# A change to a kernel

A Trainium2 kernel in raw Bass. Each change is traced through the code before it is run; then its result is given, and at the end why.

## The inputs

The reference program's inputs, by name, type and shape:

~~~text
L0_attn_a_x: float32 [2, 1024, 128]
L0_attn_a_w_attn: float32 [128, 384]
L0_attn_a_w_proj: float32 [128, 128]
L0_attn_a_lambda_q1: float32 [4]
L0_attn_a_lambda_q2: float32 [4]
L0_attn_a_lambda_k1: float32 [4]
L0_attn_a_lambda_k2: float32 [4]
L0_attn_a_gamma: float32 [8]
L0_attn_b_Wq: float32 [128, 1024]
L0_attn_b_bq: float32 [1024]
L0_attn_b_Wk: float32 [128, 1024]
L0_attn_b_bk: float32 [1024]
L0_attn_b_Wv: float32 [128, 1024]
L0_attn_b_bv: float32 [1024]
L0_attn_b_Wo: float32 [1024, 128]
L0_attn_b_bo: float32 [128]
L0_ffn_W: float32 [128, 128]
L0_ffn_Wp: float32 [32, 128]
L0_ffn_bp: float32 [32]
L0_ffn_sim: float32 [32, 4]
L0_ffn_temp: float32 [1]
L0_ffn_Wd0: float32 [1, 128]
L0_ffn_Wu0: float32 [128, 1]
L0_ffn_Wd1: float32 [2, 128]
L0_ffn_Wu1: float32 [128, 2]
L0_ffn_Wd2: float32 [4, 128]
L0_ffn_Wu2: float32 [128, 4]
L0_ffn_Wd3: float32 [8, 128]
L0_ffn_Wu3: float32 [128, 8]
~~~

## The kernel

This version passes the check below. Parts that the changes do not touch are left out, as marked.

~~~python
from contextlib import ExitStack
import concourse.bass as bass
from concourse import mybir
F32 = mybir.dt.float32
BF16 = mybir.dt.bfloat16
ALU = mybir.AluOpType
ACT = mybir.ActivationFunctionType
X = mybir.AxisListType.X
P = 128
D = 128
BATCH = 2
T = 1024
NT = T // P
TILES = BATCH * NT
# ... lines 15 to 18 left out
A_HD = 4
A_V = 8
GROUPS = 8
TERM_Q = (0, 0, 1, 0, 1, 2)
TERM_K = (0, 1, 0, 2, 1, 0)
M_ROW = len(TERM_Q) * A_HD
H = 16
C = 64
HID = H * C
QKV = 4 * HID
# ... lines 29 to 32 left out
FT = 4
class Count:
    def __init__(self, sem, per, first=0):
        self.sem, self.per, self.first, self.n = sem, per, first, 0
    def at(self, it, k):
        return it * self.per + (self.first + k)
    def next(self, it):
        self.n += 1
# ... lines 41 to 53 stand in the diff
        ps_t = ctx.enter_context(nc.psum_tensor("a1_ps_t", [P, 2, FT * P], F32))
        ps_qk = ctx.enter_context(nc.psum_tensor("a1_ps_qk", [P, 2, 2, FT * P], F32))
        ps_v = ctx.enter_context(nc.psum_tensor("a1_ps_v", [P, FT * P], F32))
        ps_n = ctx.enter_context(nc.psum_tensor("a1_ps_n", [PROJ, E], F32))
        x_loaded = sem("x_loaded")
        first_loaded = sem("first_loaded")
        loaded = sem("loaded")
        filled = sem("filled")
# ... lines 62 to 67 left out
        qkv_taken = sem("qkv_taken", 3 * S)
# ... lines 69 to 75 left out
        piece = lambda s: slice(s * FT, (s + 1) * FT)
        cols = lambda s: slice(s * FT * P, (s + 1) * FT * P)
        first = ("ident", "w_attn")
        rest = [name for name in loads if name not in first]
        @block.sync
        def _(sp):
            sp.dma_start(x_all[:], a["x"]).then_inc(x_loaded.sem, 16)
            for name in rest[0::2]:
                sp.dma_start(k[name][:], a[name]).then_inc(loaded.sem, 16)
            sp.wait_ge(loaded.sem, 16 * len(rest))
        def parts(eng_ns, eng, step, rows, i, s):
            left = qk[:, i, cols(s)]
            for part in range(3):
                dst = rows[:, part, cols(s)]
                eng_ns.tensor_copy(dst, left).then_inc(step.sem, 1)
                eng.wait_ge(step.sem, step.next(0))
                if part < 2:
                    eng_ns.tensor_tensor(left, left, dst, ALU.subtract).then_inc(step.sem, 1)
                    eng.wait_ge(step.sem, step.next(0))
# ... lines 95 to 100 stand in the diff
            for s in range(S):
                nc.vector.tensor_tensor(xn[:, piece(s)], xn[:, piece(s)],
                                        st[:, 3, piece(s)].unsqueeze(2).broadcast_to([P, FT, D]), ALU.mult).then_inc(xn_ready.sem, 1)
            dve.wait_ge(loaded.sem, 16 * len(rest))
            lams = k["lams"]
            nc.vector.tensor_tensor(k["tmp"][:, 0:2, :], lams[:, 0:4:2, :], lams[:, 1:4:2, :], ALU.mult).then_inc(const_step.sem, 1)
            dve.wait_ge(const_step.sem, const_step.next(0))
            nc.vector.tensor_reduce(lams[:, 2, 0:2], k["tmp"][:, 0:2, :], X, ALU.add).then_inc(const_step.sem, 1)
            dve.wait_ge(const_step.sem, const_step.next(0))
            nc.vector.tensor_scalar(t32[:, 4, 0:1], k["temp"][:], CLAMP_MAX, None, ALU.min).then_inc(const_step.sem, 1)
            dve.wait_ge(const_step.sem, const_step.next(0))
            nc.vector.tensor_tensor(t32[:, 0, :], k["sim"][:], k["sim"][:], ALU.mult).then_inc(const_step.sem, 1)
            dve.wait_ge(const_step.sem, const_step.next(0))
            for s in range(S):
                dve.wait_ge(qkv_taken.sem, 3 * s + 1)
                parts(nc.vector, dve, q_step, rows_q, 0, s)
            dve.wait_ge(norm_psum.sem, 1)
            nc.vector.tensor_copy(t32[:, 1, :], ps_n[:]).then_inc(const_step.sem, 1)
            dve.wait_ge(const_step.sem, const_step.next(0))
            dve.wait_ge(norm_ready.sem, 1)
            nc.vector.tensor_scalar(t32[:, 3, :], t32[:, 2, :], 1e-12, None, ALU.max).then_inc(const_step.sem, 1)
            dve.wait_ge(const_step.sem, const_step.next(0))
            nc.vector.reciprocal(t32[:, 5, :], t32[:, 3, :]).then_inc(const_step.sem, 1)
            dve.wait_ge(const_step.sem, const_step.next(0))
            nc.vector.tensor_tensor(t32[:, 0, :], k["sim"][:], t32[:, 5, :], ALU.mult).then_inc(const_step.sem, 1)
            dve.wait_ge(const_step.sem, const_step.next(0))
            dve.wait_ge(exps_done.sem, 2)
            nc.vector.tensor_scalar(k["simn"][:], t32[:, 0, :], t32[:, 4, 1:2], None, ALU.mult).then_inc(const_step.sem, 1)
            dve.wait_ge(const_step.sem, const_step.next(0))
            nc.vector.tensor_tensor(k["tmp"][:, 3, 0:1], lams[:, 0, 0:1], lams[:, 0, 1:2], ALU.subtract).then_inc(const_step.sem, 1)
            dve.wait_ge(const_step.sem, const_step.next(0))
            nc.vector.tensor_scalar(k["lam"][:], k["tmp"][:, 3, 0:1], LAMBDA_INIT, None, ALU.add).then_inc(const_step.sem, 1)
            dve.wait_ge(const_step.sem, const_step.next(0))
            nc.vector.tensor_scalar(k["gamma8"][:], k["gamma"][:], 1.0 - LAMBDA_INIT, None, ALU.mult).then_inc(const_step.sem, 1)
            dve.wait_ge(const_step.sem, const_step.next(0))
            const_step.check()
        @block.gpsimd
        def _(pool):
# ... lines 139 to 144 stand in the diff
            for s in range(S):
                pool.wait_ge(qkv_taken.sem, 3 * s + 2)
                parts(nc.gpsimd, pool, k_step, rows_k, 1, s)
            pool.wait_ge(const_step.sem, 5)
            nc.gpsimd.tensor_tensor(t32[:, 2, :], t32[:, 1, :], k["ph"][0:PROJ, 0:E], ALU.pow).then_inc(norm_ready.sem, 1)
        @block.scalar
        def _(act):
            for name in first:
                act.dma_start(k[name][:], a[name]).then_inc(first_loaded.sem, 16)
            for name in rest[1::2]:
                act.dma_start(k[name][:], a[name]).then_inc(loaded.sem, 16)
            def copy_xnT(s):
# ... lines 157 to 162 stand in the diff
                act.wait_ge(qkv_psum.sem, 3 * s + 1)
                nc.scalar.activation(qk[:, 0, cols(s)], ps_qk[:, s % 2, 0], ACT.Copy, scale=1.0 / A_HD).then_inc(qkv_taken.sem, 1)
# ... lines 165 to 171 stand in the diff
        @block.tensor
        def _(pe):
            def turn(s):
                pe.wait_ge(xn_ready.sem, s + 1)
                if s >= 2:
                    pe.wait_ge(xnT_ready.sem, s - 1)
                for n in range(FT):
                    last = nc.tensor.transpose(ps_t[:, s % 2, n * P:(n + 1) * P], xn[:, s * FT + n, :], k["ident"][:])
                last.then_inc(xnT_psum.sem, 1)
            pe.wait_ge(first_loaded.sem, 16 * len(first))
            turn(0)
            for s in range(S):
# ... lines 184 to 186 left out
                for i in range(2):
                    if s >= 2:
                        pe.wait_ge(qkv_taken.sem, 3 * (s - 2) + i + 1)
                    nc.tensor.matmul(ps_qk[:, s % 2, i], k["w_attn"][:, i * D:(i + 1) * D], xnT[:, cols(s)],
                                     start=True, stop=True).then_inc(qkv_psum.sem, 1)
                if s >= 1:
                    pe.wait_ge(qkv_taken.sem, 3 * s)
# ... lines 194 to 197 left out
            pe.wait_ge(filled.sem, 3)
            pe.wait_ge(const_step.sem, 4)
            nc.tensor.matmul(ps_n[:], k["ones32"][:], t32[:, 0, :], start=True, stop=True).then_inc(norm_psum.sem, 1)
def layernorm_statistics(nc, dve, step, x, xn, sq, st, it):
    n = xn.shape[1]
    step.n = 0
    nc.vector.tensor_reduce(st[:, 0, :], x, X, ALU.add).then_inc(step.sem, 1)
    dve.wait_ge(step.sem, step.next(it))
    nc.vector.scalar_tensor_tensor(xn[:], st[:, 0, :].unsqueeze(2).broadcast_to([P, n, D]), -1.0 / D, x,
                                   ALU.mult, ALU.add).then_inc(step.sem, 1)
    dve.wait_ge(step.sem, step.next(it))
    nc.vector.tensor_tensor(sq[:], xn[:], xn[:], ALU.mult).then_inc(step.sem, 1)
    dve.wait_ge(step.sem, step.next(it))
# ... lines 211 to 273 stand in the diff
                pool.wait_ge(bias_step.sem, bias_step.next(0))
                if part < 2:
# ... lines 276 to 459 stand in the diff
    with ExitStack() as ctx:
        sb = lambda n, s, d=F32: ctx.enter_context(nc.sbuf_tensor("a3_" + n, s, d))
        sem = lambda n, per: Count(ctx.enter_context(nc.semaphore("a3_" + n)), per)
        sq = sb("sq", [P, TILES * HV, A_V])
        ms = sb("ms", [P, 4, TILES * HV])
        nrm = sb("nrm", [P, TILES * HV, A_V])
        nT = sb("nT", [P, TILES * P])
        ps_t = ctx.enter_context(nc.psum_tensor("a3_ps_t", [P, TILES * P], F32))
        ps_o = ctx.enter_context(nc.psum_tensor("a3_ps_o", [P, TILES, D], F32))
        stat_step = sem("stat_step", 4)
        root_ready = sem("root_ready", 1)
        scaled = sem("scaled", 2 * S)
# ... lines 472 to 476 left out
        piece = lambda s: slice(s * FT, (s + 1) * FT)
        heads = lambda s: slice(s * FT * HV, (s + 1) * FT * HV)
        cols = lambda s: slice(s * FT * P, (s + 1) * FT * P)
        @block.vector
        def _(dve):
            a = att[:].rearrange("p n (h c) -> p (n h) c", c=A_V)
            nc.vector.tensor_tensor(sq[:], a, a, ALU.mult).then_inc(stat_step.sem, 1)
            dve.wait_ge(stat_step.sem, 1)
            nc.vector.tensor_reduce(ms[:, 0, :], sq[:], X, ALU.add).then_inc(stat_step.sem, 1)
            dve.wait_ge(stat_step.sem, 2)
            nc.vector.tensor_scalar(ms[:, 1, :], ms[:, 0, :], 1.0 / A_V, EPS, ALU.mult, ALU.add).then_inc(stat_step.sem, 1)
            dve.wait_ge(root_ready.sem, 1)
            nc.vector.reciprocal(ms[:, 3, :], ms[:, 2, :]).then_inc(stat_step.sem, 1)
            dve.wait_ge(stat_step.sem, 4)
            for s in range(S):
                nc.vector.tensor_tensor(nrm[:, heads(s)], a[:, heads(s)],
                                        ms[:, 3, heads(s)].unsqueeze(2).broadcast_to([P, FT * HV, A_V]), ALU.mult).then_inc(scaled.sem, 1)
                dve.wait_ge(scaled.sem, 2 * s + 1)
                nc.vector.tensor_tensor(nrm[:, heads(s)], nrm[:, heads(s)],
                                        gamma8[:].unsqueeze(1).broadcast_to([P, FT * HV, A_V]), ALU.mult).then_inc(scaled.sem, 1)
            for s in range(S):
                dve.wait_ge(o_psum.sem, s + 1)
                nc.vector.tensor_tensor(x_all[:, piece(s)], ps_o[:, piece(s)], x_all[:, piece(s)], ALU.add).then_inc(added.sem, 1)
            dve.wait_ge(added.sem, S)
        @block.scalar
        def _(act):
            act.wait_ge(stat_step.sem, 3)
            nc.scalar.activation(ms[:, 2, :], ms[:, 1, :], ACT.Sqrt).then_inc(root_ready.sem, 1)
            for s in range(S):
                act.wait_ge(nT_psum.sem, s + 1)
                nc.scalar.copy(nT[:, cols(s)], ps_t[:, cols(s)]).then_inc(nT_ready.sem, 1)
        @block.tensor
        def _(pe):
            for s in range(S):
                pe.wait_ge(scaled.sem, 2 * s + 2)
# ... lines 512 to 520 left out
def phase_f(nc, tag, x_all, k, out_dram):
    S = TILES // FT
    with ExitStack() as ctx:
        sb = lambda n, s, d=F32: ctx.enter_context(nc.sbuf_tensor(f"{tag}_{n}", s, d))
        sem = lambda n, per: Count(ctx.enter_context(nc.semaphore(f"{tag}_{n}")), per)
        xn = sb("xn", [P, TILES, D])
        sq = sb("sq", [P, TILES, D])
# ... lines 528 to 552 left out
        exp_done = sem("exp_done", 1)
# ... lines 554 to 560 left out
        piece = lambda s: slice(s * FT, (s + 1) * FT)
# ... lines 562 to 640 left out
                    last = nc.tensor.transpose(ps_a[:, tile(n)], xn[:, n, :], k["ident"][:])
# ... lines 642 to 658 left out
                    last = nc.tensor.transpose(ps_a[0:E * R_PAD, tile(n)], down[:, n].rearrange("p e r -> p (e r)"), k["ident"][:])
# ... lines 660 to 672 left out
def phase_b(nc, x_all, k):
    ROWS = 4
    FIRST = C // 2
    CH = ([(0, j, FIRST) for j in range(0, FIRST, ROWS)] + [(0, j, C - j) for j in range(FIRST, C, ROWS)]
          + [(1, j, FIRST - j) for j in range(0, FIRST, ROWS)])
    N = len(CH)
# ... lines 679 to 681 left out
    IB = P // H
    Q_BANK, T_BANK, V_BANK, ACC_BANK = 0, 1, 2, 4
# ... lines 684 to 688 left out
    with ExitStack() as ctx:
        sb = lambda n, s, d=F32: ctx.enter_context(nc.sbuf_tensor("b_" + n, s, d))
        sem = lambda n, per: Count(ctx.enter_context(nc.semaphore("b_" + n)), per)
# ... lines 692 to 703 left out
        sq = p_ring[:, 1].rearrange("p (n d) -> p n d", n=TILES)
        ps = ctx.enter_context(nc.psum_tensor("b_ps", [P, 8, 512], F32))
# ... lines 706 to 721 left out
        exp_done = sem("exp_done", N)
# ... lines 723 to 735 left out
        def chunk(ring, c):
            half, j0, n = CH[c]
# ... lines 738 to 745 left out
        def values(c):
            j0 = CH[c][1]
            bank, j = V_BANK + j0 // FIRST, j0 % FIRST
            return ps[:, bank, j * H:(j + ROWS) * H].rearrange("p (j h) -> p j h", h=H)
        @block.vector
        def _(dve):
            def multiply(it, buf, c, first):
                half, j0, n = CH[c]
# ... lines 754 to 767 left out
            def maxima(it, half, last=False):
                q = ps[:, Q_BANK].rearrange("p (i h) -> p i h", h=H)
                t = ps[:, T_BANK].rearrange("p (i h) -> p i h", h=H)
                back = slice(C - 1, C - 1 - FIRST, -1) if half == 0 else slice(FIRST - 1, None, -1)
                at = lambda r: r[:].rearrange("p (h c) -> p c h", h=H)[:, back, :]
                dve.wait_ge(q_psum.sem, q_psum.at(it, half + 1))
                dve.wait_ge(scan_done.sem, scan_done.at(it, 4))
                if half == 1 and not last:
                    dve.wait_ge(key_taken.sem, key_taken.at(it + 1, 2))
                nc.vector.tensor_tensor(m[:, half], q, at(kmax), ALU.mult).then_inc(m_step.sem, 1)
                nc.vector.tensor_tensor(t, q, at(kmin), ALU.mult).then_inc(m_step.sem, 1)
                dve.wait_ge(m_step.sem, m_step.at(it, 3 * half + 2))
                nc.vector.tensor_tensor(m[:, half], t, m[:, half], ALU.max).then_inc(m_step.sem, 1)
# ... lines 781 to 816 left out
            for s in range(TILES // FT):
                piece = slice(s * FT, (s + 1) * FT)
# ... lines 819 to 834 left out
        def _(pool):
            def shift(it, c):
                half = CH[c][0]
# ... lines 838 to 875 left out
        def _(pe):
# ... lines 877 to 896 left out
            def vals(it, buf, part):
                linear(V_BANK + part, buf, 2, part).then_inc(v_psum.sem, 1)
            def add_up(ring, bank, c):
                half, j0, n = CH[c]
                rows = chunk(ring, c)
                for r in reversed(range(ROWS)) if n == ROWS else range(ROWS):
                    j = j0 + r
                    valid = min(FIRST, C - FIRST * half - j)
                    for b in range(0, valid, IB):
                        hi = min(valid, b + IB)
                        width = (hi - b) * H
# ... lines 908 to 918 left out
            def tile(it, buf, first, last):
                for c in range(N):
                    half = CH[c][0]
                    if c in BEGIN and not first:
                        pe.wait_ge(finish_step.sem, finish_step.at(it - 1, 2 * half + 2))
                    pe.wait_ge(exp_done.sem, exp_done.at(it, c + 1))
                    add_up(p_ring, ACC_BANK + 2 * half + 1, c).then_inc(p_summed.sem, 1)
# ... lines 926 to 946 left out
                    add_up(ev_ring, ACC_BANK + 2 * half, c).then_inc(ev_summed.sem, 1)
# ... lines 948 to 950 left out
                    last = nc.tensor.transpose(ps[:, ACC_BANK + s, n * P:(n + 1) * P], xn[:, s * FT + n, :], k["ident"][:])
# ... lines 952 to 963 left out
def build(nc, a, out):
    with ExitStack() as ctx, ExitStack() as ctx_a:
        sb = lambda n, s, d=F32: ctx.enter_context(nc.sbuf_tensor(n, s, d))
        sb_a = lambda n, s, d=F32: ctx_a.enter_context(nc.sbuf_tensor(n, s, d))
        x_all = sb("x_all", [P, TILES, D])
        k = {}
        for name, shape, dt in (
            ("ident", [P, P], F32), ("wT", [P, D], F32), ("wpT", [P, PROJ], F32), ("wdT", [P, E * R_PAD], F32),
            ("wu", [E * R_PAD, D], F32), ("bp", [PROJ, 1], F32), ("sim", [PROJ, E], F32), ("temp", [PROJ, 1], F32),
            ("rank4", [P, E], F32), ("wqkv", [P, 4, HID], F32), ("bo", [P, D], F32), ("wo", [P, HID // P, D], F32),
            ("reset_max", [P, HID // 2], BF16), ("reset_min", [P, HID // 2], BF16),
        ):
            k[name] = sb("k_" + name, shape, dt)
        loads = list(k)
        for name, shape in (("pw", [P, 64]), ("ph", [P, 64]), ("ones32", [PROJ, PROJ]), ("simn", [PROJ, E]), ("lam", [P, 1]),
                            ("gamma8", [P, A_V]), ("tmp", [P, 4, A_HD])):
            k[name] = sb("k_" + name, shape)
        k["ones3"] = sb("ones3", [3, P], BF16)
        k["bias3"] = sb("bias3", [3, 4, HID], BF16)
# ... lines 983 to 999 stand in the diff
        phase_b(nc, x_all, k)
        phase_f(nc, "f2", x_all, k, out)
def kernel(**inputs):
    import ml_dtypes
    import numpy as np
    import concourse.bacc as bacc
    from concourse.bass_utils import run_bass_kernel_spmd as run
    i = {n: np.asarray(v) for n, v in inputs.items()}
    A, B, F = "L0_attn_a_", "L0_attn_b_", "L0_ffn_"
    bf = ml_dtypes.bfloat16
    rows = lambda v, n=P: np.ascontiguousarray(np.broadcast_to(v, (n,) + v.shape))
    x = i[A + "x"]
    column = np.arange(HID).reshape(H, C)
    by_query = column[:, ::-1].T.reshape(HID)
    by_key = column.T.reshape(HID)
    arrays = {
        "x": x, "w_attn": i[A + "w_attn"], "w_proj": i[A + "w_proj"],
        "lams": rows(np.stack([i[A + "lambda_q1"], i[A + "lambda_k1"], i[A + "lambda_q2"], i[A + "lambda_k2"]])),
        "gamma": rows(i[A + "gamma"]),
# ... lines 1019 to 1025 stand in the diff
    wd = np.zeros((E, R_PAD, D), np.float32)
    wu = np.zeros((E, R_PAD, D), np.float32)
    for e in range(E):
        d, u = i[F + f"Wd{e}"], i[F + f"Wu{e}"]
        wd[e, :d.shape[0]] = d
        wu[e, :u.shape[1]] = u.T
    arrays["wdT"] = wd.reshape(E * R_PAD, D).T
    arrays["wu"] = wu.reshape(E * R_PAD, D)
    arrays["ident"] = np.eye(P, dtype=np.float32)
    arrays["ident_b"] = np.eye(P, dtype=np.float32).astype(bf)
# ... lines 1036 to 1052 stand in the diff
    arrays["reset_min"] = rows(np.where(first, BIG, -BIG).astype(bf))
    nc = bacc.Bacc("TRN2", target_bir_lowering=False, num_devices=1)
    feeds, args = {}, {}
    for name, v in arrays.items():
        v = np.ascontiguousarray(v)
        feeds[f"in_{name}"] = v
        args[name] = nc.dram_tensor(f"in_{name}", v.shape, mybir.dt.from_np(v.dtype), kind="ExternalInput").ap()
    args["x"] = args["x"].rearrange("b (n p) d -> p (b n) d", p=P)
    out = nc.dram_tensor("out", x.shape, F32, kind="ExternalOutput").ap()
# ... lines 1062 to 1064 left out
~~~

## The check

Each version is built for the chip and then run in the instruction-level simulator with its race detector on. The run must end, and the outputs must be finite and agree with the reference within bounds. A version can fail by a data race, a semaphore race, a deadlock, NaN or inf, wrong values, a read of memory that it has not written, or a refusal by the build. The simulator fills memory that was never written with NaN and refuses most reads of bytes that still belong to an earlier tile. The race detector takes semaphore waits and drains, with what follows from them, as order. Queue order serves between TensorE's matmuls and transposes, except in the row-tile case below; on another engine it does not order a compute instruction's write after an earlier compute instruction's read, whatever the distance. It also counts as data races, when nothing orders them, two engines on one PSUM bank and 32-partition quadrant, reads included; two matmuls from different row tiles of one tiling mode into one bank and quadrant; and two Pool instructions in which different Q7 cores both read or both write the same 16 partitions, the cores being counted from each operand's start partition. A wait on an engine's compute instruction covers its earlier compute instructions. Most reads of SBUF or PSUM bytes last written under another tensor's name are refused, padding included.

## Change 1, to the kernel above

~~~diff
--- before.py
+++ after.py
@@ -41,13 +41,12 @@
         return self.at(it, self.n)
     def check(self):
         assert self.n == self.per, (self.sem, self.n, self.per)
-def phase_a1(nc, a, loads, x_all, k, t32, rows_q, rows_k, v_nat):
+def phase_a1(nc, a, loads, x_all, k, t32, rows_q, rows_k, rq, rk, v1, sq):
     S = TILES // FT
     with ExitStack() as ctx:
         sb = lambda n, s, d=F32: ctx.enter_context(nc.sbuf_tensor("a1_" + n, s, d))
         sem = lambda n, per=0: Count(ctx.enter_context(nc.semaphore("a1_" + n)), per)
         xn = sb("xn", [P, TILES, D])
-        sq = sb("sq", [P, TILES, D])
         st = sb("st", [P, 4, TILES])
         xnT = sb("xnT", [P, TILES * P])
         qk = sb("qk", [P, 2, TILES * P])
@@ -95,6 +94,7 @@
         @block.vector
         def _(dve):
             nc.vector.memset(k["ones3"][:], 1.0)
+            nc.vector.memset(rq[:], 0.0)
             dve.wait_ge(x_loaded.sem, 16)
             layernorm_statistics(nc, dve, stat_step, x_all[:], xn, sq, st, 0)
             dve.wait_ge(rstd_ready.sem, 1)
@@ -139,6 +139,10 @@
             nc.gpsimd.memset(k["pw"][:], -0.5).then_inc(filled.sem, 1)
             nc.gpsimd.memset(k["ph"][:], 0.5).then_inc(filled.sem, 1)
             nc.gpsimd.memset(k["ones32"][:], 1.0).then_inc(filled.sem, 1)
+            nc.gpsimd.memset(v1[:], 0.0).then_inc(filled.sem, 1)
+            pool.wait_ge(filled.sem, 4)
+            nc.gpsimd.memset(v1[:, :, :, A_V:A_V + 1], 1.0).then_inc(filled.sem, 1)
+            nc.gpsimd.memset(rk[:], 1.0).then_inc(filled.sem, 1)
             pool.wait_ge(filled.sem, 3)
             pool.wait_ge(stat_step.sem, 5)
             nc.gpsimd.tensor_tensor(st[:, 3, :], st[:, 2, :], k["pw"][:, 0:TILES], ALU.pow).then_inc(rstd_ready.sem, 1)
@@ -157,6 +161,7 @@
                 act.wait_ge(xnT_psum.sem, s + 1)
                 nc.scalar.copy(xnT[:, cols(s)], ps_t[:, s % 2]).then_inc(xnT_ready.sem, 1)
             copy_xnT(0)
+            act.wait_ge(filled.sem, 5)
             for s in range(S):
                 if s + 1 < S:
                     copy_xnT(s + 1)
@@ -165,7 +170,7 @@
                 act.wait_ge(qkv_psum.sem, 3 * s + 2)
                 nc.scalar.copy(qk[:, 1, cols(s)], ps_qk[:, s % 2, 1]).then_inc(qkv_taken.sem, 1)
                 act.wait_ge(qkv_psum.sem, 3 * s + 3)
-                nc.scalar.copy(v_nat[:, piece(s)], ps_v[:].rearrange("p (n d) -> p n d", n=FT)).then_inc(qkv_taken.sem, 1)
+                nc.scalar.copy(v1[:, piece(s), :, 0:A_V], ps_v[:].rearrange("p (n v c) -> p n v c", n=FT, c=A_V)).then_inc(qkv_taken.sem, 1)
             act.wait_ge(const_step.sem, 3)
             nc.scalar.activation(k["lams"][:, 0, 0:2], k["lams"][:, 2, 0:2], ACT.Exp).then_inc(exps_done.sem, 1)
             nc.scalar.activation(t32[:, 4, 1:2], t32[:, 4, 0:1], ACT.Exp).then_inc(exps_done.sem, 1)
@@ -211,63 +216,82 @@
     nc.vector.tensor_reduce(st[:, 1, :], sq[:], X, ALU.add).then_inc(step.sem, 1)
     dve.wait_ge(step.sem, step.next(it))
     nc.vector.tensor_scalar(st[:, 2, :], st[:, 1, :], 1.0 / D, EPS, ALU.mult, ALU.add).then_inc(step.sem, 1)
-def phase_a2(nc, rows_q, rows_k, v_nat, att, k):
+def phase_a2(nc, rows_q, rows_k, rq, rk, v1, att, k):
     JOBS = BATCH * GROUPS
     with ExitStack() as ctx:
         sb = lambda n, s, d=F32: ctx.enter_context(nc.sbuf_tensor("a2_" + n, s, d))
-        sem = lambda n, per, first=0: Count(ctx.enter_context(nc.semaphore("a2_" + n)), per, first)
-        rq = sb("rq", [P, 2, T], BF16)
-        rk = sb("rk", [P, 2, T], BF16)
-        v1 = sb("v1", [P, NT, 2, 32])
-        negm = sb("negm", [P, NT, 4])
+        sem = lambda n, per=1: Count(ctx.enter_context(nc.semaphore("a2_" + n)), per)
+        negm = sb("negm", [P, 2, NT, 4])
         mrows = sb("mrows", [P, NT, P], BF16)
-        ex = sb("ex", [P, 2 * 4, T])
+        ex = sb("ex", [P, 3, 4, 512])
         o_sb = sb("o_sb", [P, T])
         rd = sb("rd", [P, NT, 4])
-        oh = sb("oh", [P, NT, 4, A_V])
-        turned = sb("turned", [P, NT, P])
-        bias_parts = sb("bias_parts", [1, 3, QKV], BF16)
+        oh = sb("oh", [P, NT * 2, 2, A_V])
+        bias_parts = sb("bias_parts", [P, 3, QKV // P], BF16)
         ps = ctx.enter_context(nc.psum_tensor("a2_ps", [P, 8, 512], F32))
-        ready = sem("ready", 3)
+        units = [(t, hh) for t in range(4) for hh in ((0, 1), (2, 3))] + [(t, (hh,)) for t in range(4, NT) for hh in range(4)]
+        groups = [(0, sbk) for sbk in range(4)] + [(1, sbk) for sbk in range(NT)]
+        U, G = len(units), len(groups)
+        STEPS = 4 * G
+        ST_SLOTS, ST_BANK, O_BANK, ITEM_BANK = 3, 0, 3, 4
+        EARLY, EARLY_ROWS, TURN_ITEM = 5, 3, 6
+        ready = sem("ready")
         scaled = sem("scaled", 2)
         bias_step = sem("bias_step", 5)
         bias_moved = ctx.enter_context(nc.semaphore("a2_bias_moved"))
-        units = [(t, (0, 1, 2, 3)) for t in range(4)] + [(t, hh) for t in range(4, NT) for hh in ((0, 1), (2, 3))]
-        steps = [(sbk, hh) for sbk in range(NT) for hh in range(4)]
-        Q_BANK, K_BANK, MAX_BANK, TURN_BANK, O_BANK = 4, 0, 0, 4, 6
-        rows_psum = sem("rows_psum", 3)
-        rows_sb = sem("rows_sb", 2)
-        sc_psum = sem("sc_psum", len(units))
-        max_done = sem("max_done", len(units))
-        max_step = sem("max_step", 5)
-        max_added = sem("max_added", 1)
-        v1_ready = sem("v1_ready", 1)
-        st_psum = sem("st_psum", len(steps))
-        exp_done = sem("exp_done", len(steps))
-        av_done = sem("av_done", len(steps))
-        o_copied = sem("o_copied", 1, 1)
-        oT_psum = sem("oT_psum", 1)
-        turned_ready = sem("turned_ready", 1)
-        out_step = sem("out_step", 7, 8)
+        spread = [ctx.enter_context(nc.semaphore(f"a2_spread{g}")) for g in range(GROUPS)]
+        SPREAD = 16 * 2 * 4 * len(TERM_Q)
+        item_psum = sem("item_psum")
+        item_taken = sem("item_taken")
+        split_step = sem("split_step", 5)
+        rows_added = sem("rows_added")
+        st_psum = sem("st_psum", STEPS)
+        exp_done = sem("exp_done", STEPS)
+        values_done = sem("values_done", G)
+        o_copied = sem("o_copied", 2)
+        divided = sem("divided", 2)
+        out_step = sem("out_step", 2)
         block = ctx.enter_context(nc.Block())
-        def base(u):
-            return 4 * ((u + 1) % 2)
-        def pair(bank):
-            return ps[:, bank:bank + 2, :].rearrange("p a b -> p (a b)")
-        def all_jobs(eng, job):
-            with eng.Fori(0, GROUPS - 1) as g:
-                job(g, 0, 2 * g, (g, 1, 2 * g + 1))
-                job(g, 1, 2 * g + 1, (g + 1, 0, 2 * g + 2))
-            job(GROUPS - 1, 0, JOBS - 2, (GROUPS - 1, 1, JOBS - 1))
-            job(GROUPS - 1, 1, JOBS - 1, None)
+        def items(n):
+            later = [("max", n + 1, u) for u in range(0 if n < 0 else EARLY, U) if n + 1 < JOBS]
+            if n >= 1:
+                later.insert(min(TURN_ITEM, len(later)), ("turn", n - 1, 0))
+            early = [("max", n + 2, u) for u in range(EARLY) if n + 2 < JOBS]
+            if n + 1 < JOBS:
+                early.insert(min(EARLY_ROWS, len(early)), ("rows", n + 1, 0))
+            return later + early
+        ITEMS = [item for n in range(-1, JOBS) for item in items(n)] + [("turn", JOBS - 1, 0)]
+        number = {item: i for i, item in enumerate(ITEMS)}
+        def item_banks(i):
+            return ps[:, ITEM_BANK + 2 * (i % 2):ITEM_BANK + 2 * (i % 2) + 2, :].rearrange("p a b -> p (a b)")
+        def queries_of(half, sbk):
+            lo = max(512 * half, sbk * P)
+            return lo, 512 * half + 512
         @block.gpsimd
         def _(pool):
+            def split(n):
+                pool.wait_ge(item_taken.sem, number[("max", n, U - 1)] + 1)
+                if n >= 1:
+                    pool.wait_ge(item_psum.sem, number[("rows", n - 1, 0)] + 1)
+                dst = mrows[:].rearrange("p n (h r) -> p n h r", h=4)
+                for part in range(3):
+                    rows = dst[:, :, :, M_ROW + part]
+                    nc.gpsimd.tensor_copy(rows, negm[:, n % 2]).then_inc(split_step.sem, 1)
+                    pool.wait_ge(split_step.sem, split_step.at(n, 2 * part + 1))
+                    if part < 2:
+                        nc.gpsimd.tensor_tensor(negm[:, n % 2], negm[:, n % 2], rows, ALU.subtract).then_inc(split_step.sem, 1)
+                        pool.wait_ge(split_step.sem, split_step.at(n, 2 * part + 2))
+            def combine(n):
+                g, b = n // BATCH, n % BATCH
+                pool.wait_ge(divided.sem, divided.at(n, 2))
+                nc.gpsimd.tensor_scalar(oh[:, :, 1, :], oh[:, :, 1, :], k["lam"][:], None, ALU.mult).then_inc(out_step.sem, 1)
+                pool.wait_ge(out_step.sem, out_step.at(n, 1))
+                dst = att[:, b * NT:(b + 1) * NT, g * 2 * A_V:(g + 1) * 2 * A_V].rearrange("p n (v c) -> p n v c", v=2)
+                heads = oh[:].rearrange("p (n v) s c -> p n v s c", n=NT)
+                nc.gpsimd.tensor_tensor(dst, heads[:, :, :, 0, :], heads[:, :, :, 1, :], ALU.subtract).then_inc(out_step.sem, 1)
             nc.gpsimd.memset(mrows[:], 0.0).then_inc(ready.sem, 1)
-            nc.gpsimd.memset(o_sb[:], 0.0).then_inc(ready.sem, 1)
-            nc.gpsimd.memset(v1[:, :, :, A_V + 1:], 0.0)
-            nc.gpsimd.memset(v1[:, :, :, A_V:A_V + 1], 1.0).then_inc(ready.sem, 1)
             nc.gpsimd.tensor_scalar(k["wqkv"][:, 0, :], k["wqkv"][:, 0, :], 0.125, None, ALU.mult).then_inc(scaled.sem, 1)
-            nc.gpsimd.tensor_scalar(k["bias"][:, 0:HID], k["bias"][:, 0:HID], 0.125, None, ALU.mult).then_inc(scaled.sem, 1)
+            nc.gpsimd.tensor_scalar(k["bias"][0:HID // 32, :], k["bias"][0:HID // 32, :], 0.125, None, ALU.mult).then_inc(scaled.sem, 1)
             pool.wait_ge(scaled.sem, 2)
             for part in range(3):
                 nc.gpsimd.tensor_copy(bias_parts[:, part, :], k["bias"][:]).then_inc(bias_step.sem, 1)
@@ -276,184 +300,185 @@
                     nc.gpsimd.tensor_tensor(k["bias"][:], k["bias"][:], bias_parts[:, part, :],
                                             ALU.subtract).then_inc(bias_step.sem, 1)
                     pool.wait_ge(bias_step.sem, bias_step.next(0))
+            pool.wait_ge(ready.sem, 1)
+            split(0)
+            for n in range(JOBS):
+                if n >= 1:
+                    combine(n - 1)
+                if n + 1 < JOBS:
+                    split(n + 1)
+            combine(JOBS - 1)
+            pool.wait_ge(out_step.sem, out_step.at(JOBS - 1, 2))
         @block.sync
         def _(sp):
+            def spread_rows(g):
+                for h in range(4):
+                    src = slice((4 * g + h) * A_HD, (4 * g + h + 1) * A_HD)
+                    for t in range(len(TERM_Q)):
+                        dst = slice(32 * h + t * A_HD, 32 * h + (t + 1) * A_HD)
+                        sp.dma_start(rq[dst, g], rows_q[src, TERM_Q[t]]).then_inc(spread[g], 16)
+                        sp.dma_start(rk[dst, g], rows_k[src, TERM_K[t]]).then_inc(spread[g], 16)
+            spread_rows(0)
             sp.wait_ge(bias_step.sem, 5)
             for part in range(3):
                 sp.dma_start(k["bias3"][part:part + 1].rearrange("p i c -> p (i c)"), bias_parts[:, part, :]).then_inc(bias_moved, 16)
+            for g in range(1, GROUPS):
+                spread_rows(g)
             sp.wait_ge(bias_moved, 48)
         @block.tensor
         def _(pe):
-            pe.wait_ge(ready.sem, 3)
-            def spread(g, b, it, sel, rows, bank):
-                for half in range(2):
-                    for part in range(3):
-                        last = nc.tensor.matmul(ps[:, bank + half, :], sel[:, part, bass.ds(g * P, P)],
-                                                rows[:, part, b * T + half * 512:b * T + half * 512 + 512],
-                                                start=part == 0, stop=part == 2)
-                last.then_inc(rows_psum.sem, 1)
-            def maxima_scores(b, it):
-                pe.wait_ge(rows_sb.sem, rows_sb.at(it, 2))
-                for u, (t, heads) in enumerate(units):
-                    if u >= 2:
-                        pe.wait_ge(max_done.sem, max_done.at(it, u - 1))
-                    n = (t + 1) * P
-                    banks = {hh: base(u) + i * (4 // len(heads)) for i, hh in enumerate(heads)}
-                    for c in range(0, n, 512):
-                        w = min(512, n - c)
-                        for hh in heads:
-                            r = slice(32 * hh, 32 * hh + 32)
-                            nc.tensor.matmul(ps[:, banks[hh] + c // 512, 0:w], rq[r, b, t * P:(t + 1) * P], rk[r, b, c:c + w],
-                                             start=True, stop=c + w < n)
-                    c = t * P
-                    for hh in heads:
-                        last = nc.tensor.matmul(ps[:, banks[hh] + c // 512, c % 512:c % 512 + P], k["ident_b"][:], k["mask"][:],
-                                                start=False, stop=True)
-                    last.then_inc(sc_psum.sem, 1)
-            def turn(it):
-                pe.wait_ge(o_copied.sem, o_copied.at(it, 0))
-                if not (isinstance(it, int) and it == JOBS):
-                    pe.wait_ge(max_done.sem, max_done.at(it, len(units) - 1))
+            def maximum_scores(n, u):
+                i = number[("max", n, u)]
+                g, b = n // BATCH, n % BATCH
+                t, heads = units[u]
+                if u == 0 and b == 0:
+                    pe.wait_ge(spread[g], SPREAD)
+                if i >= 2:
+                    pe.wait_ge(item_taken.sem, i - 1)
+                dst = item_banks(i)
+                width = (t + 1) * P
+                for at, hh in enumerate(heads):
+                    r = slice(32 * hh, 32 * hh + 32)
+                    for c in range(0, width, 512):
+                        w = min(512, width - c)
+                        nc.tensor.matmul(dst[:, 512 * at + c:512 * at + c + w], rq[r, g, b, t * P:(t + 1) * P], rk[r, g, b, c:c + w],
+                                         start=True, stop=c + w < width)
+                for at, hh in enumerate(heads):
+                    c = 512 * at + t * P
+                    last = nc.tensor.matmul(dst[:, c:c + P], k["ident_b"][:], k["mask"][:], start=False, stop=True)
+                last.then_inc(item_psum.sem, 1)
+            def maximum_rows(n):
+                i = number[("rows", n, 0)]
+                pe.wait_ge(item_taken.sem, i - 1)
+                pe.wait_ge(split_step.sem, split_step.at(n, 5))
                 for t in range(NT):
-                    last = nc.tensor.transpose(ps[:, TURN_BANK + t // 4, t % 4 * P:(t % 4 + 1) * P], o_sb[:, t * P:(t + 1) * P],
-                                               k["ident"][:])
-                last.then_inc(oT_psum.sem, 1)
-            def maxima_rows(it):
-                pe.wait_ge(max_step.sem, max_step.at(it, 5))
+                    last = nc.tensor.matmul(item_banks(i)[:, t * P:(t + 1) * P], mrows[:, t, :], k["ident_b"][:], start=True, stop=True)
+                last.then_inc(item_psum.sem, 1)
+            def turn(n):
+                i = number[("turn", n, 0)]
+                pe.wait_ge(item_taken.sem, i - 1)
+                pe.wait_ge(o_copied.sem, o_copied.at(n, 2))
                 for t in range(NT):
-                    last = nc.tensor.matmul(ps[:, MAX_BANK + t // 4, t % 4 * P:(t % 4 + 1) * P], mrows[:, t, :], k["ident_b"][:],
-                                            start=True, stop=True)
-                last.then_inc(rows_psum.sem, 1)
-            def scores(b, it, n):
-                sbk, hh = steps[n]
-                if n == 0:
-                    pe.wait_ge(max_added.sem, max_added.at(it, 1))
-                if n >= 3:
-                    pe.wait_ge(exp_done.sem, exp_done.at(it, n - 2))
+                    last = nc.tensor.transpose(item_banks(i)[:, t * P:(t + 1) * P], o_sb[:, t * P:(t + 1) * P], k["ident"][:])
+                last.then_inc(item_psum.sem, 1)
+            def item(kind, n, u):
+                if kind == "max":
+                    maximum_scores(n, u)
+                elif kind == "rows":
+                    maximum_rows(n)
+                else:
+                    turn(n)
+            def scores(n, at, hh):
+                g, b = n // BATCH, n % BATCH
+                half, sbk = groups[at]
+                s = STEPS * n + 4 * at + hh
+                if at == 0 and hh == 0:
+                    pe.wait_ge(rows_added.sem, n + 1)
+                if s >= ST_SLOTS:
+                    pe.wait_ge(exp_done.sem, s - ST_SLOTS + 1)
                 r = slice(32 * hh, 32 * hh + 32)
-                width = T - sbk * P
-                bank = 2 * (n % 3)
-                for c in range(0, width, 512):
-                    w = min(512, width - c)
-                    last = nc.tensor.matmul(ps[:, bank + c // 512, 0:w], rk[r, b, sbk * P:(sbk + 1) * P],
-                                            rq[r, b, sbk * P + c:sbk * P + c + w], start=True, stop=c > 0)
-                    if c == 0:
-                        last = nc.tensor.matmul(ps[:, bank, 0:P], k["ident_b"][:], k["mask_t"][:], start=False, stop=True)
+                lo, hi = queries_of(half, sbk)
+                diagonal = lo == sbk * P
+                dst = ps[:, ST_BANK + s % ST_SLOTS]
+                last = nc.tensor.matmul(dst[:, 0:hi - lo], rk[r, g, b, sbk * P:(sbk + 1) * P], rq[r, g, b, lo:hi],
+                                        start=True, stop=not diagonal)
+                if diagonal:
+                    last = nc.tensor.matmul(dst[:, 0:P], k["ident_b"][:], k["mask_t"][:], start=False, stop=True)
                 last.then_inc(st_psum.sem, 1)
-            def values(it, sbk):
-                if sbk == 0:
-                    pe.wait_ge(v1_ready.sem, v1_ready.at(it, 1))
-                pe.wait_ge(exp_done.sem, exp_done.at(it, 4 * sbk + 4))
-                t0 = sbk * P
-                for lo, hi in ((0, 512), (512, T)):
-                    lo = max(lo, t0)
-                    if lo < hi:
-                        for hh in range(4):
-                            last = nc.tensor.matmul(ps[32 * hh:32 * hh + 32, O_BANK + lo // 512, lo % 512:(hi - 1) % 512 + 1],
-                                                    v1[:, sbk, hh // 2, :], ex[:, 4 * (sbk % 2) + hh, lo - t0:hi - t0],
-                                                    start=sbk == 0, stop=sbk == (3 if hi == 512 else NT - 1))
-                            if hi == T:
-                                last.then_inc(av_done.sem, 1)
-            def job(g, b, it, following):
-                maxima_scores(b, it)
-                maxima_rows(it)
-                turn(it)
-                for n in range(len(steps)):
-                    if 2 * (n % 3) == TURN_BANK and n < 3:
-                        pe.wait_ge(turned_ready.sem, turned_ready.at(it, 1))
-                    scores(b, it, n)
-                    if n >= 4 and n % 4 == 3:
-                        values(it, n // 4 - 1)
-                values(it, NT - 1)
-                if following:
-                    spread(*following, k["sel_q"], rows_q, Q_BANK)
-                    spread(*following, k["sel_k"], rows_k, K_BANK)
-            spread(0, 0, 0, k["sel_q"], rows_q, Q_BANK)
-            spread(0, 0, 0, k["sel_k"], rows_k, K_BANK)
-            assert base(len(units) - 1) != TURN_BANK == base(len(units) - 2)
-            all_jobs(pe, job)
-            turn(JOBS)
+            def values(n, at):
+                g, b = n // BATCH, n % BATCH
+                half, sbk = groups[at]
+                pe.wait_ge(exp_done.sem, exp_done.at(n, 4 * at + 4))
+                if sbk == 0 and (n >= 1 or half == 1):
+                    pe.wait_ge(o_copied.sem, 2 * n + half)
+                lo, hi = queries_of(half, sbk)
+                for hh in range(4):
+                    last = nc.tensor.matmul(ps[32 * hh:32 * hh + 32, O_BANK, lo - 512 * half:512],
+                                            v1[:, b * NT + sbk, 2 * g + hh // 2, :], ex[:, (G * n + at) % 3, hh, 0:hi - lo],
+                                            start=sbk == 0, stop=sbk == (3 if half == 0 else NT - 1))
+                last.then_inc(values_done.sem, 1)
+            pe.wait_ge(ready.sem, 1)
+            for kind, job, u in items(-1):
+                item(kind, job, u)
+            for n in range(JOBS):
+                todo = items(n)
+                given = 0
+                for at in range(G):
+                    for hh in range(4):
+                        scores(n, at, hh)
+                        while given * STEPS < (4 * at + hh + 1) * len(todo) and given < len(todo):
+                            item(*todo[given])
+                            given += 1
+                    if at >= 1:
+                        values(n, at - 1)
+                    elif n >= 1:
+                        values(n - 1, G - 1)
+            values(JOBS - 1, G - 1)
+            turn(JOBS - 1)
         @block.scalar
         def _(act):
-            def rows(b, it):
-                act.wait_ge(rows_psum.sem, rows_psum.at(it, 1))
-                nc.scalar.copy(rq[:, b, :], pair(Q_BANK)).then_inc(rows_sb.sem, 1)
-                act.wait_ge(rows_psum.sem, rows_psum.at(it, 2))
-                nc.scalar.activation(rk[:, b, :], pair(K_BANK), ACT.Identity, bias=k["one_rows"][:]).then_inc(rows_sb.sem, 1)
-            def take_turned(it):
-                act.wait_ge(oT_psum.sem, oT_psum.at(it, 1))
-                act.wait_ge(out_step.sem, out_step.at(it - 1, 0))
-                nc.scalar.copy(turned[:].rearrange("p n c -> p (n c)"), pair(TURN_BANK)).then_inc(turned_ready.sem, 1)
-            def job(g, b, it, following):
-                for n, (sbk, hh) in enumerate(steps):
-                    act.wait_ge(st_psum.sem, st_psum.at(it, n + 1))
-                    if n >= 8:
-                        act.wait_ge(av_done.sem, av_done.at(it, n - 7))
-                    width = T - sbk * P
-                    nc.scalar.activation(ex[:, n % 8, 0:width], pair(2 * (n % 3))[:, 0:width], ACT.Exp).then_inc(exp_done.sem, 1)
-                    if n == 0:
-                        take_turned(it)
-                act.wait_ge(av_done.sem, av_done.at(it, len(steps)))
-                nc.scalar.copy(o_sb[:], pair(O_BANK)).then_inc(o_copied.sem, 1)
-                if following:
-                    rows(*following[1:])
-            act.sem_inc(o_copied.sem, 1)
-            rows(0, 0)
-            all_jobs(act, job)
-            take_turned(JOBS)
+            def copy_o(n, half):
+                act.wait_ge(values_done.sem, values_done.at(n, 4 if half == 0 else G))
+                if n >= 1:
+                    act.wait_ge(item_psum.sem, number[("turn", n - 1, 0)] + 1)
+                nc.scalar.copy(o_sb[:, 512 * half:512 * half + 512], ps[:, O_BANK]).then_inc(o_copied.sem, 1)
+            for n in range(JOBS):
+                for at, (half, sbk) in enumerate(groups):
+                    for hh in range(4):
+                        s = STEPS * n + 4 * at + hh
+                        act.wait_ge(st_psum.sem, s + 1)
+                        if G * n + at >= 3 and hh == 0:
+                            act.wait_ge(values_done.sem, G * n + at - 2)
+                        lo, hi = queries_of(half, sbk)
+                        nc.scalar.activation(ex[:, (G * n + at) % 3, hh, 0:hi - lo], ps[:, ST_BANK + s % ST_SLOTS, 0:hi - lo],
+                                             ACT.Exp).then_inc(exp_done.sem, 1)
+                    if at == 0 and n >= 1:
+                        copy_o(n - 1, 1)
+                    if at == 4:
+                        copy_o(n, 0)
+            copy_o(JOBS - 1, 1)
         @block.vector
         def _(dve):
-            dve.wait_ge(ready.sem, 3)
-            dve.sem_inc(out_step.sem, out_step.first)
-            def maxima(g, b, it, first=False):
-                if not first:
-                    dve.wait_ge(av_done.sem, av_done.at(it, 0))
-                nc.vector.tensor_copy(
-                    v1[:, :, :, 0:A_V],
-                    v_nat[:, b * NT:(b + 1) * NT, bass.ds(g * 2 * A_V, 2 * A_V)].rearrange("p n (v c) -> p n v c", v=2)
-                ).then_inc(v1_ready.sem, 1)
-                for u, (t, heads) in enumerate(units):
-                    dve.wait_ge(sc_psum.sem, sc_psum.at(it, u + 1))
-                    n = (t + 1) * P
-                    src = ps[:, base(u):base(u) + 4, :].rearrange("p (h a) c -> p h (a c)", h=len(heads))[:, :, 0:n]
-                    nc.vector.tensor_reduce(negm[:, t, heads[0]:heads[-1] + 1], src, X, ALU.max, negate=True).then_inc(max_done.sem, 1)
-                dve.wait_ge(max_done.sem, max_done.at(it, len(units)))
-                max_step.n = 0
-                for part in range(3):
-                    dst = mrows[:].rearrange("p n (h r) -> p n h r", h=4)[:, :, :, M_ROW + part]
-                    nc.vector.tensor_copy(dst, negm[:]).then_inc(max_step.sem, 1)
-                    dve.wait_ge(max_step.sem, max_step.next(it))
-                    if part < 2:
-                        nc.vector.tensor_tensor(negm[:], negm[:], dst, ALU.subtract).then_inc(max_step.sem, 1)
-                        dve.wait_ge(max_step.sem, max_step.next(it))
-                max_step.check()
-                dve.wait_ge(rows_psum.sem, rows_psum.at(it, 3))
-                nc.vector.tensor_tensor(rq[:, b, :], rq[:, b, :], pair(MAX_BANK), ALU.add).then_inc(max_added.sem, 1)
-            def normalise(g, b, it):
-                dve.wait_ge(turned_ready.sem, turned_ready.at(it + 1, 1))
-                out_step.n = 0
-                o4 = turned[:].rearrange("p n (h c) -> p n h c", h=4)
-                nc.vector.reciprocal(rd[:], o4[:, :, :, A_V]).then_inc(out_step.sem, 1)
-                dve.wait_ge(out_step.sem, out_step.next(it))
-                sub1 = rd[:].rearrange("p n (v s) -> p n v s", s=2)[:, :, :, 1]
-                nc.vector.tensor_scalar(sub1, sub1, k["lam"][:], None, ALU.mult).then_inc(out_step.sem, 1)
-                dve.wait_ge(out_step.sem, out_step.next(it))
-                for n in range(0, NT, 2):
-                    nc.vector.tensor_tensor(oh[:, n:n + 2], o4[:, n:n + 2, :, 0:A_V],
-                                            rd[:, n:n + 2].unsqueeze(3).broadcast_to([P, 2, 4, A_V]),
-                                            ALU.mult).then_inc(out_step.sem, 1)
-                    dve.wait_ge(out_step.sem, out_step.next(it))
-                oh5 = oh[:].rearrange("p n (v s) c -> p n v s c", s=2)
-                dst = att[:, b * NT:(b + 1) * NT, bass.ds(g * 2 * A_V, 2 * A_V)].rearrange("p n (v c) -> p n v c", v=2)
-                nc.vector.tensor_tensor(dst, oh5[:, :, :, 0, :], oh5[:, :, :, 1, :], ALU.subtract).then_inc(out_step.sem, 1)
-                dve.wait_ge(out_step.sem, out_step.next(it))
-                out_step.check()
-            def job(g, b, it, following):
-                if following:
-                    maxima(*following)
-                normalise(g, b, it)
-            maxima(0, 0, 0, True)
-            all_jobs(dve, job)
+            def maximum(n, u):
+                i = number[("max", n, u)]
+                t, heads = units[u]
+                dve.wait_ge(item_psum.sem, i + 1)
+                if u == 0 and n >= 2:
+                    dve.wait_ge(split_step.sem, split_step.at(n - 2, 5))
+                src = item_banks(i).rearrange("p (h c) -> p h c", h=len(heads))[:, :, 0:(t + 1) * P]
+                nc.vector.tensor_reduce(negm[:, n % 2, t, heads[0]:heads[-1] + 1], src, X, ALU.max,
+                                        negate=True).then_inc(item_taken.sem, 1)
+            def add_rows(n):
+                g, b = n // BATCH, n % BATCH
+                i = number[("rows", n, 0)]
+                dve.wait_ge(item_psum.sem, i + 1)
+                nc.vector.tensor_tensor(rq[:, g, b, :], rq[:, g, b, :], item_banks(i), ALU.add).then_inc(item_taken.sem, 1)
+                dve.wait_ge(item_taken.sem, i + 1)
+                dve.sem_inc(rows_added.sem, 1)
+            def divide(n):
+                i = number[("turn", n, 0)]
+                dve.wait_ge(item_psum.sem, i + 1)
+                if n >= 1:
+                    dve.wait_ge(out_step.sem, out_step.at(n - 1, 2))
+                o = item_banks(i).rearrange("p (a c) -> p a c", c=32)
+                d = rd[:].rearrange("p n h -> p (n h)")
+                nc.vector.reciprocal(d, o[:, :, A_V]).then_inc(divided.sem, 1)
+                dve.wait_ge(divided.sem, divided.at(n, 1))
+                nc.vector.tensor_tensor(oh[:].rearrange("p n s c -> p (n s) c"), o[:, :, 0:A_V],
+                                        d.unsqueeze(2).broadcast_to([P, NT * 4, A_V]), ALU.mult).then_inc(divided.sem, 1)
+                dve.wait_ge(divided.sem, divided.at(n, 2))
+                dve.sem_inc(item_taken.sem, 1)
+            def item(kind, n, u):
+                if kind == "max":
+                    maximum(n, u)
+                elif kind == "rows":
+                    add_rows(n)
+                else:
+                    divide(n)
+            for n in range(-1, JOBS):
+                for kind, job, u in items(n):
+                    item(kind, job, u)
+            divide(JOBS - 1)
 def phase_a3(nc, x_all, att, w_proj, ident, gamma8):
     S = TILES // FT
     HV = D // A_V
@@ -983,17 +1008,19 @@
         t32 = sb("t32", [PROJ, 6, E])
         for name, shape, dt in (
             ("w_attn", [P, 3 * D], F32), ("w_proj", [P, D], F32), ("ident_b", [P, P], BF16), ("mask", [P, P], BF16),
-            ("mask_t", [P, P], BF16), ("sel_q", [P, 3, GROUPS * P], BF16), ("sel_k", [P, 3, GROUPS * P], BF16),
-            ("one_rows", [P, 1], F32), ("bias", [1, QKV], F32), ("lams", [P, 4, A_HD], F32), ("gamma", [P, A_V], F32),
+            ("mask_t", [P, P], BF16),
+            ("bias", [P, QKV // P], F32), ("lams", [P, 4, A_HD], F32), ("gamma", [P, A_V], F32),
         ):
             k[name] = sb_a("k_" + name, shape, dt)
             loads.append(name)
         rows_q = sb_a("rows_q", [P, 3, BATCH * T], BF16)
         rows_k = sb_a("rows_k", [P, 3, BATCH * T], BF16)
-        v_nat = sb_a("v_nat", [P, TILES, D])
+        rq = sb_a("rq", [P, GROUPS, BATCH, T], BF16)
+        rk = sb_a("rk", [P, GROUPS, BATCH, T], BF16)
+        v1 = sb_a("v1", [P, TILES, GROUPS * 2, 32])
         att = sb_a("att", [P, TILES, D])
-        phase_a1(nc, a, loads, x_all, k, t32, rows_q, rows_k, v_nat)
-        phase_a2(nc, rows_q, rows_k, v_nat, att, k)
+        phase_a1(nc, a, loads, x_all, k, t32, rows_q, rows_k, rq, rk, v1, att)
+        phase_a2(nc, rows_q, rows_k, rq, rk, v1, att, k)
         phase_a3(nc, x_all, att, k["w_proj"], k["ident"], k["gamma8"])
         ctx_a.close()
         phase_f(nc, "f1", x_all, k, None)
@@ -1019,7 +1046,7 @@
         "wT": i[F + "W"].T, "wpT": i[F + "Wp"].T, "bp": i[F + "bp"][:, None], "sim": i[F + "sim"],
         "temp": rows(i[F + "temp"], PROJ),
         "wqkv": np.stack([i[B + "Wq"][:, by_query], i[B + "Wk"][:, by_key], i[B + "Wv"][:, by_key], i[B + "Wk"]], 1),
-        "bias": np.concatenate([i[B + "bq"][by_query], i[B + "bk"][by_key], i[B + "bv"][by_key], i[B + "bk"]])[None],
+        "bias": np.concatenate([i[B + "bq"][by_query], i[B + "bk"][by_key], i[B + "bv"][by_key], i[B + "bk"]]).reshape(P, QKV // P),
         "bo": rows(i[B + "bo"]),
         "wo": i[B + "Wo"][by_query].reshape(HID // P, P, D).transpose(1, 0, 2),
     }
@@ -1036,17 +1063,6 @@
     later = np.triu(np.ones((P, P), np.float32), 1)
     arrays["mask"] = (NEG * later).astype(bf)
     arrays["mask_t"] = (NEG * later.T).astype(bf)
-    for name, terms in (("sel_q", TERM_Q), ("sel_k", TERM_K)):
-        sel = np.zeros((P, 3, GROUPS, 4, 32), np.float32)
-        for g in range(GROUPS):
-            for h in range(4):
-                for t, part in enumerate(terms):
-                    for d in range(A_HD):
-                        sel[(4 * g + h) * A_HD + d, part, g, h, t * A_HD + d] = 1.0
-        arrays[name] = sel.reshape(P, 3, GROUPS * P).astype(bf)
-    one = np.zeros((4, 32, 1), np.float32)
-    one[:, M_ROW:M_ROW + 3] = 1.0
-    arrays["one_rows"] = one.reshape(P, 1)
     arrays["rank4"] = rows(np.arange(E, 0, -1).astype(np.float32))
     first = (np.arange(HID // 2) % C == 0)
     arrays["reset_max"] = rows(np.where(first, -BIG, BIG).astype(bf))
~~~

### Trace

1. Hunks in order.
   - a1 signature: `v_nat` goes; `rq, rk, v1, sq` come in, and the local `sq` goes.
   - DVE memset of `rq`.
   - Pool memsets of `v1`, its ones column and `rk`, on `filled` 4, 5, 6.
   - ACT waits `filled` 5 and copies V into `v1`.
   - a2 rewritten: DMA spread with `spread[g]`; new `negm`, `ex`, `oh`, `bias_parts`; banks 0-2 scores, 3 output, 4-7 items; semaphores `item_psum`, `item_taken`, `split_step`, `rows_added`, `values_done`, `o_copied`, `divided`, `out_step`; all five engines' loops.
   - build: `sel_*`, `one_rows` and `v_nat` go; `bias` becomes [P, 32]; `rq`, `rk`, `v1` are allocated; `att` is passed as `sq`.
   - host: `bias` reshaped, selector arrays removed.

2. Space, bytes per partition. Large terms: `rq`, `rk`, `v1` at 32768 each; rows 24576; `wqkv` 16384; `bias3`, `x_all`, `att` at 8192 each; `wo` 4096; reset arrays 2048. These total 169,... recomputed: 98304 + 24576 + 16384 + 24576 + 4096 + 2048 = 169984. The small constants add about 7 KB, giving near 177000. a1 adds 8192 + 256 + 8192 + 16384 = 33024, so about 210000. a2 adds 256 + 2048 + 24576 + 4096 + 128 + 1024 + 192 = 32320. The Trainium skill's SBUF page gives about 208 KiB usable (212992), so about 2.9 KB is spare. `PROJ`, `E`, `R_PAD` are in left-out lines, but `PROJ` and `E * R_PAD` are first dimensions, so each is bounded by 128 partitions, and the tensors they size likely stay small. It fits.

3. a1 fills. Are ones or zeros able to land over V? Pool counts `filled` to 4, waits 4, writes the ones column (5), then `rk` (6). ACT's `act.wait_ge(filled.sem, 5)` precedes its write of columns 0:8. V's shape is [P, 4, 16, 8] on both sides. The older waits at 3 still mean the first three memsets. `sq` under the name `att` is written before it is read, and a2's `combine` writes every (g, b) slice of `att` before a3 reads it.

4. Bias. Row p holds flat elements 32p to 32p+31, so the query part is rows 0 to HID//32 = 32, as scaled. The DMA to `bias3` moves 128 x 32 elements into 1 x 4096 in the same flat order, after `bias_step` 5.

5. Spread. Each group issues 2 * 4 * 6 = 48 DMAs, 768 increments, and `SPREAD` = 16*2*4*6 = 768. The wait is for the full total, so sharing one semaphore is harmless. Rows 24 to 31 of each quadrant keep 0 in `rq` and 1 in `rk`, so maxima are unaffected until `add_rows` writes rows 24-26.

6. Items: PSUM hazards. U = 24. Item i uses banks 4,5 or 6,7 and waits `item_taken` >= i-1, that is, item i-2 consumed. A pair unit puts heads at 512*at, so different row tiles get different banks; single-head units use one row tile. The mask matmul follows with `start=False` in the bank its own `start=True` cleared. Reuse by another head passes through DVE's read. No conflict here.

7. Scores and values. Score s uses bank s % 3 and waits `exp_done` >= s-2. `ex` slot (12n+at) % 3 is reused only after `values_done` >= 12n+at-2, the group three back. Heads write bank 3 in four separate quadrants, so each `start` clears only its own. `values(n, 4)` waits `o_copied` 2n+1, and `values(n, 0)` waits 2n; these match the two copies per job. Ordered.

8. Pool and DVE. `split(n)` waits all 24 maxima of n and the previous `rows` matmul; `maximum(n, 0)` waits `split_step.at(n-2, 5)` for the `negm` half. `divide` waits `combine` of n-1. The `sem_inc` in `divide` comes after a wait for its last multiply, so `item_taken` keeps its order. Pool runs `combine(n-1)` then `split(n+1)`. The first needs the turn at position 6, the second gates `rows` near the end, so a middle job moves.

9. Does the turn's position on PE suit its wait in a middle job? For n = 5, `later` has 19 maxima with the turn inserted at 6, then 5 early maxima and `rows`: 26 items. Item 6 is given when 6*48 < steps*26, at step 12, which is at=2, hh=3. `turn(4)` waits `o_copied.at(4, 2)` = 10. ACT makes the tenth copy, `copy_o(4, 1)`, after at==0 of job 5, on `values_done.at(4, 12)` = 60. PE issued that `values(4, 11)` after group 0's scores, before step 12. The wait is met.

10. Job 14: `("max", 15, u)` for u 5 to 23 gives 19, plus the turn and `rows`: 21 items. Position 6 is reached when 288 < 21*steps, at step 14. Also met.

11. Job 15, the last: JOBS = 16. `n + 1 < JOBS` is 16 < 16, false, so `later` starts empty, and `later.insert(min(TURN_ITEM, len(later)), ("turn", n - 1, 0))` puts the turn at index 0. `early` is empty and no `rows` is added. `todo` is just `[("turn", 14, 0)]`.
    PE runs `scores(15, 0, 0)`, then tests `given * STEPS < (4 * at + hh + 1) * len(todo)`: 0 < 1, so it enters `turn(14)` at once.
    `turn(14)` waits `o_copied.at(14, 2)` = 30. After ACT's job 14, copies through `copy_o(14, 0)` make 29.

12. Can anyone supply the thirtieth? Only `copy_o(14, 1)`, which ACT reaches under `if at == 0 and n >= 1` after all four exponentials of group 0 in job 15. ACT does hh=0 (s = 720), then waits `st_psum` >= 722, which needs `scores(15, 0, 1)`. That stands after the blocked turn on PE.
    Even past that, `copy_o(14, 1)` waits `values_done.at(14, 12)` = 180, and `values(14, 11)` is issued in `elif n >= 1: values(n - 1, G - 1)`, after group 0's hh loop. PE blocks itself through ACT both ways. No other instruction increments `o_copied`, so the cycle does not depend on timing.

13. Effects elsewhere: DVE waits for the turn's `item_psum` in `divide(14)`, and Pool waits `divided` in `combine(14)`. Both hang behind PE. The operands along the way are legal: the DVE instructions take one PSUM input, and Pool touches only SBUF.

14. Weighing: memory orders traced above close on printed waits, and space is tight but fits. The stall in the last job is certain on every schedule: with an emptied item list, `turn(14)` moves ahead of the values and copy it depends on. The forecast is a deadlock in job 15.

Verdict before the run: it deadlocks (chance of passing: 3 in 100).

### Result

The version deadlocked.

~~~text
DeadlockException: Deadlock detected!
simulate(): machine quiescent with 47 timeline(s) still parked — deadlock:
  core 0 I-5842: parked on SemWait { wait: SyncWait { sync_type: semaphore, id: 136, ant_name: Some("a2_o_copied"), wait_mode: sem_ge_imm, wait_value: Some(30), wait_reg: None }, receive_overhead_ns: 29 }
  core 0 I-608: parked on Sem
~~~

## Trying a fix

Steps 11 and 12 found this fault: `a2_o_copied` with value 30 is `turn(14)` waiting on PE; the I-608 line is cut. With `copy_o(n - 1, 1)` left where ACT has it, a repair must keep a turn behind group 0's scores and `values(n - 1, G - 1)`. Gating PE's pacing loop leaves `ITEMS` unchanged. Other jobs already comply.

~~~diff
--- before.py
+++ after.py
@@ -407,5 +407,6 @@
                     for hh in range(4):
                         scores(n, at, hh)
-                        while given * STEPS < (4 * at + hh + 1) * len(todo) and given < len(todo):
+                        while (given < len(todo) and given * STEPS < (4 * at + hh + 1) * len(todo)
+                               and (at >= 1 or todo[given][0] != "turn")):
                             item(*todo[given])
                             given += 1
~~~

In job 15, PE issues group 0's scores, `values(14, 11)` and `scores(15, 1, 0)` before `turn(14)`. ACT can then finish four exponentials and make copy 30. The item is still issued once and before `copy_o(15, 0)` needs it, and no count, bank number or space total changes. The remaining risk is a race or wrong value that the stop in job 15 hid; the printed waits make that less likely. Chance of passing: 82 in 100.

The patched version passed the check.

The run confirms that holding the turn until `at >= 1` ends the stall and that no later fault fails this check; it was not run on a chip. The patch cures the cycle. Jobs 1 to 14 keep their order, since their turns already came at group 2 (jobs 1 to 13) or group 3 (job 14), so nothing of the change is given up. In job 15 scores after `scores(15, 1, 0)` still stand behind the turn's wait. The printed code shows no second place to mend.

## Why change 1 failed

A wait that blocks one engine holds back every later instruction of that engine. It can be met only if every instruction of that engine on which its increment depends, directly or through other engines, was issued ahead of it. This is read from the code's order, and the run bears it out.

Before the change, `turn(it)` stood in job `it`, after the last `values(it - 1, NT - 1)` of the job before. The waits are ordinary semaphore waits, so a chip would hang too; not run there.

The trace in hindsight. The forecast was right. Steps 11 and 12 decided it, and their 29, 30, 720, 722 and 180 all recount.

Steps 9 and 10 hold as well: 26 items put the turn at group 2, hh 3 (288 < 12*26 = 312), and 21 items put it at the fourteenth score (288 < 294). That explains why only the last job stalls.

Step 2 rested partly on left-out lines, bounding `PROJ`, `E` and `R_PAD` without their values. The patched version, which differs only in the pacing loop's condition, passed; that settles for this check the doubts about space, operands and memory order. The trace named no second fault, and none showed.

To carry over. When work is interleaved by a computed position in a list, run the last iteration with its emptied list, and check that each item's wait depends, directly or through other engines, on no instruction that its own engine issues after it.
